# A change to a kernel

A Trainium2 kernel in raw Bass. Each change is traced through the code before it is run; then its result is given, and at the end why.

## The inputs

From the reference program:

~~~python
kernel_name = 'mk_dlrm_tower_d1_rec_r8_184d38'
~~~

The reference program's inputs, by name, type and shape:

~~~text
dense_ctx: float32 [1024, 16]
ids: int32 [1024, 39]
tbl_0: float32 [1000, 16]
tbl_1: float32 [1000, 16]
tbl_2: float32 [1250, 16]
tbl_3: float32 [125000, 16]
tbl_4: float32 [1000, 16]
tbl_5: float32 [125000, 16]
tbl_6: float32 [12500, 16]
tbl_7: float32 [1250, 16]
tbl_8: float32 [125000, 16]
tbl_9: float32 [1000, 16]
tbl_10: float32 [1250, 16]
tbl_11: float32 [12500, 16]
tbl_12: float32 [12500, 16]
tbl_13: float32 [125000, 16]
tbl_14: float32 [12500, 16]
tbl_15: float32 [12500, 16]
tbl_16: float32 [1250, 16]
tbl_17: float32 [1250, 16]
tbl_18: float32 [1000, 16]
tbl_19: float32 [1250, 16]
tbl_20: float32 [12500, 16]
tbl_21: float32 [12500, 16]
tbl_22: float32 [1250, 16]
tbl_23: float32 [12500, 16]
tbl_24: float32 [1250, 16]
tbl_25: float32 [1000, 16]
tbl_26: float32 [1000, 16]
tbl_27: float32 [125000, 16]
tbl_28: float32 [125000, 16]
tbl_29: float32 [125000, 16]
tbl_30: float32 [1000, 16]
tbl_31: float32 [12500, 16]
tbl_32: float32 [125000, 16]
tbl_33: float32 [12500, 16]
tbl_34: float32 [1250, 16]
tbl_35: float32 [125000, 16]
tbl_36: float32 [12500, 16]
tbl_37: float32 [125000, 16]
tbl_38: float32 [1250, 16]
W_top1: float32 [272, 512]
b_top1: float32 [512]
W_top2: float32 [512, 256]
b_top2: float32 [256]
W_top3: float32 [256, 1]
L0_rec_W0: float32 [1521, 128]
L0_rec_W1: float32 [2496, 128]
L0_rec_W2: float32 [2496, 128]
L0_rec_b0: float32 [128]
L0_rec_b1: float32 [128]
L0_rec_b2: float32 [128]
~~~

## The kernel

This version passes the check below. Lines that stand in the diff are not repeated here, as marked.

~~~python
from contextlib import ExitStack
import numpy as np
import concourse.bass as bass
from concourse import mybir
F32 = mybir.dt.float32
F32R = mybir.dt.float32r
I32 = mybir.dt.int32
U32 = mybir.dt.uint32
ALU = mybir.AluOpType
ACT = mybir.ActivationFunctionType
AX = mybir.AxisListType
P = 128
# ... lines 13 to 25 stand in the diff
RJ, RN = 4, 16
PAIR_TILES = QI * RJ
# ... lines 28 to 34 stand in the diff
SPLIT_OPS = ((0,), (0, 1), (0, 1))
PLAIN_OPS = ((1,), (2, 3, 4), (2, 3, 4))
ORDER = ((1, 0), (2, 0, 3, 1, 4), (2, 0, 3, 1, 4))
PLAIN_RING, SPLIT_RING, ACC_RING = 4, 2, 4
SPLIT_TILE = (0, 4, 12)
SPLIT_TILES = 20
class Chunk:
    def __init__(self, g, k, first=None):
        self.g, self.k = g, k
        self.c = K * g + k
        self.edge = self.c if isinstance(self.c, int) else None
        self.like = Chunk(first, k) if first is not None else self
def count_before(sizes, layer, chunk):
    a, b, c = sizes
    step = chunk.c + layer - 2
    if chunk.edge is None or 0 <= chunk.edge + layer - 2 <= CHUNKS - 3:
        return 2 * a + b + (a + b + c) * step + (0, a, a + b)[layer]
    if step < 0:
        return (step + 2) * a + (0, a, 0)[layer]
    full = 2 * a + b + (a + b + c) * (CHUNKS - 2)
    return full + (step - (CHUNKS - 2)) * (b + c) + (0, 0, b if step == CHUNKS - 2 else 0)[layer]
def plain_no(layer, chunk, op):
    return count_before([len(x) for x in PLAIN_OPS], layer, chunk) + PLAIN_OPS[layer].index(op)
def split_no(layer, chunk, op):
# ... lines 59 to 65 stand in the diff
            return ctx.enter_context(nc.sbuf_tensor(name, shape, dt))
        def ps(name, shape):
# ... lines 68 to 74 stand in the diff
        ws = sb("ws", [P, 2, SPLIT_TILES, S], F32R)
        wt1 = sb("wt1", [P, 2, M1])
        wt1d = sb("wt1d", [DENSE, M1])
        wt2 = sb("wt2", [P, T1, M2])
        wt3 = sb("wt3", [P, T2])
        bias = sb("bias", [P, 3])
        bt1 = sb("bt1", [P, T1])
        bt2 = sb("bt2", [P, T2])
        dense_y = sb("dense_y", [33, BATCH])
# ... lines 84 to 92 stand in the diff
        hb = [sb(f"hb{n}", [P, RJ, N]) for n in (1, 2)]
        zp = sb("zp", [P, PLAIN_RING, 4, N])
        zs = sb("zs", [P, SPLIT_RING, 4, N])
        zh = sb("zh", [P, SPLIT_RING, 4, N], F32R)
        zl = sb("zl", [P, SPLIT_RING, 4, N], F32R)
# ... lines 98 to 109 stand in the diff
        wp_loaded = sem("wp_loaded")
        small_loaded = sem("small_loaded")
        w0_folded = sem("w0_folded")
# ... lines 113 to 122 stand in the diff
        l0_loaded = sem("l0_loaded")
        xa_loaded = [sem(f"xa_loaded{i}") for i in range(2)]
        hb_loaded = [sem(f"hb{n}_loaded") for n in (1, 2)]
        plain_ready = sem("plain_ready")
        plain_used = sem("plain_used")
        split_product = sem("split_product")
        high_ready = sem("high_ready")
        split_ready = sem("split_ready")
        split_used = sem("split_used")
# ... lines 132 to 138 stand in the diff
        h1_ready = sem("h1_ready")
        mlp2_done = sem("mlp2_done")
        h2_ready = sem("h2_ready")
        mlp3_done = sem("mlp3_done")
# ... lines 143 to 155 stand in the diff
        SMALL = [(wt1, "wt1"), (wt1d, "wt1d"), (wt2, "wt2"), (wt3, "wt3"), (bias, "bias"), (bt1, "bt1"),
# ... lines 157 to 162 stand in the diff
        def _(sp):
            sp.dma_start(raw[0], flat(io["w0a"][:, 0:4])).then_inc(w_loaded, 16)
            sp.dma_start(flat(wp0[:]), flat(io["w0a"][:, 4:7])).then_inc(w_loaded, 16)
            sp.dma_start(w0b, flat(io["w0b"])).then_inc(w_loaded, 16)
            for n in (1, 2):
                sp.dma_start(raw[n], flat(io[f"w{n}"][:, 0:8])).then_inc(w_loaded, 16)
                sp.dma_start(wp12[n - 1][:], io[f"w{n}"][:, 8:]).then_inc(wp_loaded, 16)
# ... lines 170 to 176 stand in the diff
                    sp.dma_start(ly[FP * c:FP * (c + 1)],
                                 window(x_rows[x.g, x.k, c:c + 1], [[N, FP], [ROT * N, 4], [1, N]])
                                 ).then_inc(l0_loaded, 16)
            def load_xa(x, i):
                sp.dma_start(xa[:, x.k % 2, i], window(x_rows[x.g, x.k, i:i + 1], [[0, RN], [QI * N, QN], [1, N]])
# ... lines 182 to 188 stand in the diff
                sp.wait_ge(plain_ready, plain_no(layer, x, op) + 1)
            def step(now, after):
                x0, x1, x2 = now
                n0, n1, n2 = after
                if n0:
                    used(0, x0, 1)
                    load_l0(n0)
                if n1:
                    used(1, x1, QI - 1)
                    load_hb(1, n1)
                    for op, free in ((2, (0, 2)), (3, (1, 3)), (4, (4,))):
                        if x2:
                            used(2, x2, op)
# ... lines 202 to 246 stand in the diff
            dve.wait_ge(w_loaded, 16 * 5)
            nc.vector.tensor_tensor(raw[0], raw[0], w0b[:, 0:4 * S], ALU.add).then_inc(w0_folded, 1)
            nc.vector.tensor_tensor(flat(wp0[:]), flat(wp0[:]), w0b[:, 4 * S:], ALU.add).then_inc(w0_folded, 1)
            for layer in range(3):
                rows = ROWS0 if layer == 0 else P
                tiles = slice(SPLIT_TILE[layer], SPLIT_TILE[layer] + (4 if layer == 0 else 8))
                dve.wait_ge(w_high, layer + 1)
                nc.vector.tensor_tensor(flat(ws[0:rows, 1, tiles]), raw[layer],
                                        flat(ws[0:rows, 0, tiles]).bitcast(F32), ALU.subtract).then_inc(w_low, 1)
            dve.wait_ge(w_low, 3)
# ... lines 257 to 264 stand in the diff
                n = plain_no(layer, x, op)
                if x.edge is None or n >= PLAIN_RING:
                    dve.wait_ge(plain_used, n - PLAIN_RING + 1)
                a, b = operands(layer, x, op)
                out = z_slot(zp, plain_no(layer, x.like, op) % PLAIN_RING, layer, TILES0[1] if layer == 0 else 4)
                nc.vector.tensor_tensor(out, a, b, ALU.mult).then_inc(plain_ready, 1)
            def split(layer, x, op):
                n = split_no(layer, x, op)
                if x.edge is None or n >= SPLIT_RING:
                    dve.wait_ge(split_ready, n - SPLIT_RING + 1)
                a, b = operands(layer, x, op)
                out = z_slot(zs, split_no(layer, x.like, op) % SPLIT_RING, layer)
                nc.vector.tensor_tensor(out, a, b, ALU.mult).then_inc(split_product, 1)
            def low(layer, x, op):
                n = split_no(layer, x.like, op) % SPLIT_RING
# ... lines 280 to 300 stand in the diff
                    split(0, x0, 0)
                    plain(0, x0, 1)
                if x1:
                    dve.wait_ge(xa_loaded[x1.k % 2], 16 * QI * (2 * x1.g + x1.k // 2 + 1))
                    dve.wait_ge(hb_loaded[0], 16 * (x1.c + 1))
                    split(1, x1, 0)
# ... lines 307 to 321 stand in the diff
                    split(2, x2, 0)
                    plain(2, x2, 2)
                    split(2, x2, 1)
                    low(2, x2, 0)
                    plain(2, x2, 3)
                    low(2, x2, 1)
                    plain(2, x2, 4)
            for c in (-2, -1, 0):
# ... lines 330 to 348 stand in the diff
                a = acc_no(layer, x)
                out = acc[acc_no(layer, x.like) % ACC_RING][:]
                for op in ops:
                    first, final = op == ORDER[layer][0], op == ORDER[layer][-1]
                    if first and (x.edge is None or a >= ACC_RING):
                        pe.wait_ge(acc_copied, a - ACC_RING + 1)
                    tiles = TILES0[op] if layer == 0 else RJ
                    if op in PLAIN_OPS[layer]:
                        pe.wait_ge(plain_ready, plain_no(layer, x, op) + 1)
                        slot = plain_no(layer, x.like, op) % PLAIN_RING
                        w = wp0 if layer == 0 else wp12[layer - 1]
                        t0 = 0 if layer == 0 else RJ * (op - 2)
                        passes = [(w[:, t0 + j, :], zp[0:rows, slot, j, :]) for j in range(tiles)]
                        used = plain_used
                    else:
                        pe.wait_ge(split_ready, split_no(layer, x, op) + 1)
                        slot = split_no(layer, x.like, op) % SPLIT_RING
                        t0 = SPLIT_TILE[layer] + RJ * op
                        passes = []
                        for j in range(tiles):
                            high, low = ws[0:rows, 0, t0 + j, :], ws[0:rows, 1, t0 + j, :]
                            zhj, zlj = zh[0:rows, slot, j, :], zl[0:rows, slot, j, :]
                            passes += [(low, zhj), (high, zlj), (high, zhj)]
                        used = split_used
                    for n, (w, z) in enumerate(passes):
                        last = nc.tensor.matmul(out, w, z, start=(first and n == 0),
# ... lines 375 to 386 stand in the diff
            def mlp2(g):
                pe.wait_ge(h1_ready, g + 1)
                for t in range(T2):
                    for s in range(T1):
                        last = nc.tensor.matmul(h2_ps[:, t, :], wt2[:, s, t * P:(t + 1) * P], h1[:, s, :],
                                                start=(s == 0), stop=(s == T1 - 1))
                last.then_inc(mlp2_done, 1)
            def mlp3(g):
                pe.wait_ge(h2_ready, g + 1)
                for s in range(T2):
# ... lines 397 to 414 stand in the diff
                    layer_ops(2, x2, ORDER[2][:2])
                    if group_done is not None:
                        mlp2(group_done)
                    layer_ops(2, x2, ORDER[2][2:3])
# ... lines 419 to 440 stand in the diff
        @block.scalar
        def _(act):
            def high(layer, x, op):
                n = split_no(layer, x, op)
                slot = split_no(layer, x.like, op) % SPLIT_RING
                rows = ROWS0 if layer == 0 else P
                if x.edge is None or n >= SPLIT_RING:
# ... lines 448 to 462 stand in the diff
            def hidden(layer, x, src, rows):
                n = count_before([1, 1, 0], layer, x)
                relu(hst[rows, :], src[rows, :], layer).then_inc(h_copied, 1)
                act.wait_ge(h_copied, n + 1)
                act.dma_start(h_rows[layer][x.g, x.k], hst[rows, :]).then_inc(h_stored[layer], 16)
            low_rows, high_rows = slice(0, H), slice(H, S)
            def out0(x):
                act.wait_ge(split_used, split_no(0, x, 0) + 1)
                src = acc[acc_no(0, x.like) % ACC_RING]
                if x.edge == 1:
# ... lines 473 to 479 stand in the diff
                src = acc[acc_no(1, x.like) % ACC_RING]
                hidden(1, x, src, high_rows)
                relu(r01[low_rows, x.k, :], src[low_rows, :], 1).then_inc(acc_copied, 1)
            def out2(x):
                act.wait_ge(plain_used, plain_no(2, x, QI - 1) + 1)
                relu(r2[:, x.k, :], acc[acc_no(2, x.like) % ACC_RING][:], 2).then_inc(acc_copied, 1)
            def mlp1(g):
                act.wait_ge(mlp1_done, g + 1)
                for t in range(T1):
                    last = nc.scalar.activation(h1[:, t, :], h1_ps[:, t, :], ACT.Relu, bias=bt1[:, t:t + 1])
                last.then_inc(h1_ready, 1)
            def mlp2(g):
                act.wait_ge(mlp2_done, g + 1)
                for t in range(T2):
                    last = nc.scalar.activation(h2[:, t, :], h2_ps[:, t, :], ACT.Relu, bias=bt2[:, t:t + 1])
                last.then_inc(h2_ready, 1)
# ... lines 496 to 507 stand in the diff
                    out2(before2)
                if x1:
# ... lines 510 to 524 stand in the diff
                    mlp3(group_done)
            act.wait_ge(w_loaded, 16 * 5)
            act.wait_ge(w0_folded, 1)
            for layer in range(3):
                rows = ROWS0 if layer == 0 else P
# ... lines 530 to 546 stand in the diff
            act.wait_ge(y_ready, GROUPS)
            act.dma_start(io["out"], y).then_inc(y_stored, 16)
            act.wait_ge(y_stored, 16)
def tile_rows0(W):
    Wp = np.zeros((FP, FP, S), W.dtype)
    Wp[:FIELDS, :FIELDS] = W.reshape(FIELDS, FIELDS, S)
    ab, ba = np.zeros((2, ROWS0, sum(TILES0), S), W.dtype)
    t = 0
    for u, tiles in enumerate(TILES0):
        for v in range(4 - tiles, 4):
            for c in range(ROT):
                for f in range(FP):
                    a, b = (f + FAR * u) % FP, (f + ROT * v + c) % FP
                    ab[FP * c + f, t] = Wp[a, b]
                    if (a - b) % FP not in (0, FP // 2):
                        ba[FP * c + f, t] = Wp[b, a]
            t += 1
    return ab, ba
def tile_rows12(W, maps):
    Wp = np.zeros((QN * QI, H, S), W.dtype)
    Wp[:FIELDS] = W.reshape(FIELDS, H, S)[:, :, maps]
    return Wp.reshape(QN, QI, RN, RJ, S).transpose(2, 0, 1, 3, 4).reshape(P, PAIR_TILES, S)
def kernel(**inputs):
    import concourse.bacc as bacc
    from concourse.bass_utils import run_bass_kernel_spmd
    a = {name: np.asarray(v) for name, v in inputs.items()}
# ... lines 573 to 580 stand in the diff
        "wt1": np.stack([np.concatenate([top1[H:S], top1[0:H]]), top1[S:2 * S]], axis=1),
        "wt1d": top1[2 * S:],
        "wt2": a["W_top2"].reshape(T1, P, M2).transpose(1, 0, 2),
        "wt3": a["W_top3"].reshape(T2, P).T,
        "bias": np.stack([a["L0_rec_b0"], a["L0_rec_b1"][direct_first], a["L0_rec_b2"]], axis=1),
        "bt1": a["b_top1"].reshape(T1, P).T,
# ... lines 587 to 598 stand in the diff
~~~

## The check

Each version is built for the chip and then run in the instruction-level simulator with its race detector on. The run must end, and the outputs must be finite and agree with the reference within bounds. A version can fail by a data race, a semaphore race, a deadlock, NaN or inf, wrong values, a read of memory that it has not written, or a refusal by the build. The simulator fills memory that was never written with NaN and refuses most reads of bytes that still belong to an earlier tile. The race detector takes semaphore waits and drains, with what follows from them, as order. Queue order serves between TensorE's matmuls and transposes, except in the row-tile case below; on another engine it does not order a compute instruction's write after an earlier compute instruction's read, whatever the distance. It also counts as data races, when nothing orders them, two engines on one PSUM bank and 32-partition quadrant, reads included; two matmuls from different row tiles of one tiling mode into one bank and quadrant; and two Pool instructions in which different Q7 cores both read or both write the same 16 partitions, the cores being counted from each operand's start partition. A wait on an engine's compute instruction covers its earlier compute instructions. Most reads of SBUF or PSUM bytes last written under another tensor's name are refused, padding included.

## Change 1, to the kernel above

~~~diff
--- before.py
+++ after.py
@@ -13,13 +13,15 @@
 FIELDS = 39
 FP = 40
 D = 16
-XGF = 72
 BATCH = 1024
 GROUPS = BATCH // P
 K = 4
 CHUNKS = GROUPS * K
-DK = D // K
-N = DK * P
+B = P // K
+N = D * B
+E = P // B
+GATHERS = FP // E
+HALF = GATHERS // 2 * D
 S = 128
 H = 64
 QI, QN = 5, 8
@@ -28,7 +30,7 @@
 ROT, ROWS0 = 3, 3 * FP
 FAR = 23
 TILES0 = (4, 3)
-DOUBLE = 2 * FP
+AGAIN = 25
 M1, M2 = 512, 256
 T1, T2 = M1 // P, M2 // P
 DENSE = 16
@@ -59,7 +61,7 @@
     return count_before([len(x) for x in SPLIT_OPS], layer, chunk) + SPLIT_OPS[layer].index(op)
 def acc_no(layer, chunk):
     return count_before([1, 1, 1], layer, chunk)
-def build(nc, io, tables):
+def build(nc, io):
     ctx = ExitStack()
     with ctx:
         def sb(name, shape, dt=F32):
@@ -68,7 +70,7 @@
             return ctx.enter_context(nc.psum_tensor(name, shape, F32))
         def sem(name):
             return ctx.enter_context(nc.semaphore(name))
-        x_rows = nc.dram_tensor("x_rows", (GROUPS, K, DOUBLE, N), F32).ap()
+        x_rows = nc.dram_tensor("x_rows", (GROUPS, K, FP + AGAIN, N), F32).ap()
         h_rows = [nc.dram_tensor(f"h{n}_rows", (GROUPS, K, H, N), F32).ap() for n in (1, 2)]
         wp0 = sb("wp0", [ROWS0, TILES0[1], S])
         wp12 = [sb(f"wp{n}", [P, RJ * len(PLAIN_OPS[n]), S]) for n in (1, 2)]
@@ -84,9 +86,11 @@
         dense = dense_y[0:DENSE, :]
         y = dense_y[32:33, :]
         ident = sb("ident", [P, P])
-        ids = sb("ids", [P, FIELDS], I32)
-        xg = sb("xg", [P, XGF, D])
-        xt = sb("xt", [FP, 2, N])
+        ids = sb("ids", [P, K, GATHERS], I32)
+        table_start = sb("table_start", [P, GATHERS], I32)
+        index = sb("index", [P, K, GATHERS], I32)
+        xg = sb("xg", [P, K, GATHERS, D])
+        xt = sb("xt", [HALF, 2, 2, E, B])
         lx = sb("lx", [ROWS0, 2, N])
         ly = sb("ly", [ROWS0, 4, N])
         xa = sb("xa", [P, 2, QI, N])
@@ -98,12 +102,12 @@
         hst = sb("hst", [P, N])
         r01 = sb("r01", [P, K, N])
         r2 = sb("r2", [P, K, N])
-        sum01 = sb("sum01", [P, 2, P])
-        sum2 = sb("sum2", [P, P])
+        sum01 = sb("sum01", [P, K, B])
+        sum2 = sb("sum2", [P, K, B])
         h1 = sb("h1", [P, T1, P])
         h2 = sb("h2", [P, T2, P])
         acc = [ps(f"acc{k}", [P, N]) for k in range(ACC_RING)]
-        xt_ps = [ps(f"xt_ps{i}", [P, N]) for i in range(2)]
+        xt_ps = [ps(f"xt_ps{i}", [P, 2, P]) for i in range(2)]
         h1_ps = ps("h1_ps", [P, T1, P])
         h2_ps = ps("h2_ps", [P, 4, P])
         w_loaded = sem("w_loaded")
@@ -113,10 +117,11 @@
         w_high = sem("w_high")
         w_low = sem("w_low")
         ident_zeroed = sem("ident_zeroed")
-        pad_zeroed = sem("pad_zeroed")
         ident_made = sem("ident_made")
         ids_loaded = sem("ids_loaded")
-        gathered = sem("gathered")
+        starts_loaded = sem("starts_loaded")
+        index_ready = sem("index_ready")
+        gathered = [sem(f"gathered{k}") for k in range(K)]
         x_transposed = sem("x_transposed")
         xt_copied = sem("xt_copied")
         x_stored = [sem(f"x_stored{i}") for i in range(2)]
@@ -132,7 +137,6 @@
         acc_copied = sem("acc_copied")
         h_copied = sem("h_copied")
         h_stored = [sem(f"h{n}_stored") for n in (1, 2)]
-        r01_halved = sem("r01_halved")
         r01_summed = sem("r01_summed")
         r2_summed = sem("r2_summed")
         mlp1_done = sem("mlp1_done")
@@ -143,13 +147,14 @@
         y_ready = sem("y_ready")
         y_stored = sem("y_stored")
         block = ctx.enter_context(nc.Block())
-        def steps_of(g, j, first=None):
-            f = 0 if first is None else first
-            return [Chunk(g + (j + ahead) // K, (j + ahead) % K, None if first is None else f + (j + ahead) // K)
-                    for ahead in (2, 1, 0)]
+        def loop_chunk(g, j):
+            return Chunk(g + j // K, j % K, j // K)
+        def loop_step(g, j):
+            return [loop_chunk(g, j + ahead) for ahead in (2, 1, 0)]
+        def edge_chunk(c):
+            return Chunk(c // K, c % K) if 0 <= c < CHUNKS else None
         def edge_step(c):
-            return [Chunk(x // K, x % K) if 0 <= x < CHUNKS else None for x in (c + 2, c + 1, c)]
-        LAST = CHUNKS - 1
+            return [edge_chunk(x) for x in (c + 2, c + 1, c)]
         AFTER_LOOP = range(K * (GROUPS - 1) + 1, CHUNKS)
         def window(view, steps):
             return bass.AP(view.tensor, view.offset, steps)
@@ -157,6 +162,11 @@
                  (bt2, "bt2"), (dense, "dense")]
         def flat(ap):
             return ap.rearrange("p a s -> p (a s)")
+        STORES = 4
+        def l0_operands(x):
+            return (r2[0:ROWS0, 0:2, :], hb[1][0:ROWS0]) if x.edge == 1 else (lx[:], ly[:])
+        def hb_of(layer, x):
+            return hb[0] if x.edge == CHUNKS - 1 else hb[layer - 1]
         raw = [zp[0:ROWS0, 2, 0, 0:4 * S], flat(zp[:, 0])[:, 0:8 * S], flat(zp[:, 1])[:, 0:8 * S]]
         w0b = flat(zp[0:ROWS0, 3])[:, 0:7 * S]
         @block.sync
@@ -170,7 +180,8 @@
             for dst, name in SMALL:
                 sp.dma_start(dst[:] if dst is not dense else dst, io[name]).then_inc(small_loaded, 16)
             def load_l0(x):
-                sp.wait_ge(x_stored[x.k % 2], 32 * (2 * x.g + x.k // 2 + 1))
+                sp.wait_ge(x_stored[x.k % 2], STORES * 16 * (2 * x.g + x.k // 2 + 1))
+                lx, ly = l0_operands(x)
                 for c in range(ROT):
                     sp.dma_start(lx[FP * c:FP * (c + 1)],
                                  window(x_rows[x.g, x.k], [[N, FP], [FAR * N, 2], [1, N]])).then_inc(l0_loaded, 16)
@@ -182,7 +193,7 @@
                              ).then_inc(xa_loaded[x.k % 2], 16)
             def load_hb(layer, x):
                 sp.wait_ge(h_stored[layer - 1], 16 * (x.c + 1))
-                sp.dma_start(hb[layer - 1][:], window(h_rows[layer - 1][x.g, x.k],
+                sp.dma_start(hb_of(layer, x)[:], window(h_rows[layer - 1][x.g, x.k],
                                                       [[RJ * N, RN], [0, QN], [1, RJ * N]])
                              ).then_inc(hb_loaded[layer - 1], 16)
             def used(layer, x, op):
@@ -202,45 +213,57 @@
                         for i in free:
                             load_xa(n1, i)
                 if n2:
-                    if x2:
+                    if x2 and n2.edge != CHUNKS - 1:
                         used(2, x2, QI - 1)
+                    elif n2.edge == CHUNKS - 1:
+                        used(1, x1, QI - 1)
                     load_hb(2, n2)
             c0, c1 = Chunk(0, 0), Chunk(0, 1)
             load_l0(c0)
             for i in range(QI):
                 load_xa(c0, i)
-            used(0, c0, 1)
             load_l0(c1)
             load_hb(1, c0)
             step(edge_step(-1), edge_step(0))
             step(edge_step(0), edge_step(1))
             with sp.Fori(0, GROUPS - 1) as g:
                 for j in range(1, K + 1):
-                    step(steps_of(g, j, 0), steps_of(g, j + 1, 0))
+                    step(loop_step(g, j), loop_step(g, j + 1))
             for c in AFTER_LOOP:
                 step(edge_step(c), edge_step(c + 1))
         @block.gpsimd
         def _(pool):
             def load_ids(g):
                 pool.dma_start(ids[:], io["ids"][g]).then_inc(ids_loaded, 16)
+            def make_index():
+                nc.gpsimd.tensor_tensor(index[:], ids[:], table_start[:].unsqueeze(1).to_broadcast([P, K, GATHERS]),
+                                        ALU.add).then_inc(index_ready, 1)
             def gather():
-                for f in range(FIELDS):
-                    nc.gpsimd.indirect_dma_start(
-                        xg[:, f, :], None, tables[f],
-                        bass.IndirectOffsetOnAxis(ids[:, f:f + 1].bitcast(U32), 0)).then_inc(gathered, 16)
+                for k in range(K):
+                    for m in range(GATHERS):
+                        nc.gpsimd.indirect_dma_start(
+                            xg[:, k, m, :], None, io["table"],
+                            bass.IndirectOffsetOnAxis(index[:, k, m:m + 1].bitcast(U32), 0)
+                        ).then_inc(gathered[k], 16)
             load_ids(0)
+            pool.dma_start(table_start[:], io["table_start"]).then_inc(starts_loaded, 16)
             nc.gpsimd.memset(ident[:], 0.0).then_inc(ident_zeroed, 1)
-            nc.gpsimd.memset(xg[:, FIELDS:, :], 0.0).then_inc(pad_zeroed, 1)
             pool.wait_ge(ident_zeroed, 1)
             nc.gpsimd.affine_select(out=ident[:], in_=ident[:], compare_op=ALU.not_equal, fill=1.0, base=0,
                                     pattern=[[-1, P]], channel_multiplier=1).then_inc(ident_made, 1)
+            pool.wait_ge(starts_loaded, 16)
             pool.wait_ge(ids_loaded, 16)
+            make_index()
+            pool.wait_ge(index_ready, 1)
             with pool.Fori(0, GROUPS - 1) as g:
                 gather()
-                pool.wait_ge(gathered, 16 * FIELDS * (g + 1))
                 load_ids(g + 1)
+                for k in range(K):
+                    pool.wait_ge(gathered[k], 16 * GATHERS * (g + 1))
+                pool.wait_ge(ids_loaded, 16 * (g + 2))
+                make_index()
+                pool.wait_ge(index_ready, g + 2)
                 pool.wait_ge(x_transposed, K * (g + 1))
-                pool.wait_ge(ids_loaded, 16 * (g + 2))
             gather()
         @block.vector
         def _(dve):
@@ -257,8 +280,9 @@
             def operands(layer, x, op):
                 if layer == 0:
                     tiles = TILES0[op]
+                    lx, ly = l0_operands(x)
                     return (lx[:, op:op + 1, :].to_broadcast([ROWS0, tiles, N]), ly[:, 4 - tiles:4, :])
-                return xa[:, x.k % 2, op:op + 1, :].to_broadcast([P, RJ, N]), hb[layer - 1][:]
+                return xa[:, x.k % 2, op:op + 1, :].to_broadcast([P, RJ, N]), hb_of(layer, x)[:]
             def z_slot(ring, n, layer, tiles=4):
                 return ring[0:ROWS0 if layer == 0 else P, n, 0:tiles, :]
             def plain(layer, x, op):
@@ -280,21 +304,17 @@
                 dve.wait_ge(high_ready, split_no(layer, x, op) + 1)
                 nc.vector.tensor_tensor(z_slot(zl, n, layer), z_slot(zs, n, layer),
                                         z_slot(zh, n, layer).bitcast(F32), ALU.subtract).then_inc(split_ready, 1)
-            def sum_positions(out, r, done):
-                nc.vector.tensor_reduce(out, r.rearrange("p k (d b) -> p b (k d)", b=P), AX.X,
+            def sum_positions(out, r, x, count, done):
+                chunks = slice(x.k + 1 - count, x.k + 1)
+                nc.vector.tensor_reduce(out[:, chunks], r[:, chunks].rearrange("p k (d b) -> p k b d", b=B), AX.X,
                                         ALU.add).then_inc(done, 1)
-            def half01(x):
-                half = x.k // 2
+            def pair01(x):
                 dve.wait_ge(acc_copied, acc_no(1, x) + 1)
-                sum_positions(sum01[:, half, :], r01[:, x.k - 1:x.k + 1], r01_halved)
-                if half:
-                    dve.wait_ge(r01_halved, 2 * (x.g + 1))
-                    nc.vector.tensor_tensor(sum01[:, 1, :], sum01[:, 0, :], sum01[:, 1, :],
-                                            ALU.add).then_inc(r01_summed, 1)
-            def all2(x):
+                sum_positions(sum01, r01, x, 2, r01_summed)
+            def sum_last2(x, count=2):
                 dve.wait_ge(acc_copied, acc_no(2, x) + 1)
-                sum_positions(sum2[:], r2[:], r2_summed)
-            def step(now, odd=False, group_done=None):
+                sum_positions(sum2, r2, x, count, r2_summed)
+            def step(now, odd=False, before2=None):
                 x0, x1, x2 = now
                 if x0:
                     dve.wait_ge(l0_loaded, 16 * 2 * ROT * (x0.c + 1))
@@ -307,15 +327,15 @@
                 if x0:
                     low(0, x0, 0)
                 if odd:
-                    half01(x2)
+                    pair01(x2)
                 if x1:
                     plain(1, x1, 2)
                     split(1, x1, 1)
                     low(1, x1, 0)
                     plain(1, x1, 3)
                     low(1, x1, 1)
-                    if group_done:
-                        all2(group_done)
+                    if before2 and not odd:
+                        sum_last2(before2)
                     plain(1, x1, 4)
                 if x2:
                     dve.wait_ge(hb_loaded[1], 16 * (x2.c + 1))
@@ -330,19 +350,21 @@
                 step(edge_step(c))
             with dve.Fori(0, GROUPS - 1) as g:
                 for j in range(1, K + 1):
-                    step(steps_of(g, j, 0), odd=j % 2 == 1, group_done=Chunk(g, K - 1, 0) if j == K else None)
+                    step(loop_step(g, j), odd=j % 2 == 1, before2=loop_chunk(g, j - 1))
             for c in AFTER_LOOP:
-                step(edge_step(c), odd=c % 2 == 1)
-            all2(Chunk(GROUPS - 1, K - 1))
+                step(edge_step(c), odd=c % 2 == 1, before2=edge_chunk(c - 1))
+            for c in (CHUNKS - 2, CHUNKS - 1):
+                sum_last2(edge_chunk(c), 1)
         @block.tensor
         def _(pe):
-            def transpose(g, k):
-                pe.wait_ge(gathered, 16 * FIELDS * (g + 1))
-                if k >= 2 or not isinstance(g, int):
-                    pe.wait_ge(xt_copied, K * g + k - 1)
-                for d in range(DK):
-                    last = nc.tensor.transpose(xt_ps[k % 2][0:XGF, d * P:(d + 1) * P], xg[:, :, k * DK + d],
-                                               ident[:])
+            def transpose(x):
+                pe.wait_ge(gathered[x.k], 16 * GATHERS * (x.g + 1))
+                if x.edge is None or x.edge >= 2:
+                    pe.wait_ge(xt_copied, x.c - 1)
+                columns = xg[:, x.k].rearrange("p m d -> p (m d)")
+                for half in range(2):
+                    last = nc.tensor.transpose(xt_ps[x.k % 2][0:HALF, half, :],
+                                               columns[:, half * HALF:(half + 1) * HALF], ident[:])
                 last.then_inc(x_transposed, 1)
             def layer_ops(layer, x, ops):
                 rows = ROWS0 if layer == 0 else P
@@ -375,12 +397,12 @@
                                                 stop=(final and n == len(passes) - 1))
                     last.then_inc(used, 1)
             def mlp1(g):
-                pe.wait_ge(r01_summed, g + 1)
-                pe.wait_ge(r2_summed, g + 1)
+                pe.wait_ge(r01_summed, 2 * (g + 1))
+                pe.wait_ge(r2_summed, 2 * (g + 1) + (1 if isinstance(g, int) else 0))
                 for t in range(T1):
                     m = slice(t * P, (t + 1) * P)
-                    nc.tensor.matmul(h1_ps[:, t, :], wt1[:, 0, m], sum01[:, 1, :], start=True, stop=False)
-                    nc.tensor.matmul(h1_ps[:, t, :], wt1[:, 1, m], sum2[:], start=False, stop=False)
+                    nc.tensor.matmul(h1_ps[:, t, :], wt1[:, 0, m], flat(sum01[:]), start=True, stop=False)
+                    nc.tensor.matmul(h1_ps[:, t, :], wt1[:, 1, m], flat(sum2[:]), start=False, stop=False)
                     last = nc.tensor.matmul(h1_ps[:, t, :], wt1d[:, m], dense[:, bass.ds(g * P, P)],
                                             start=False, stop=True)
                 last.then_inc(mlp1_done, 1)
@@ -397,18 +419,14 @@
                     last = nc.tensor.matmul(h2_ps[0:1, 2, :], wt3[:, s:s + 1], h2[:, s, :],
                                             start=(s == 0), stop=(s == T2 - 1))
                 last.then_inc(mlp3_done, 1)
-            def step(now, j=0, next_group=None, group_done=None):
+            def step(now, ahead, group_done=None):
                 x0, x1, x2 = now
-                if next_group is not None and j <= 2:
-                    transpose(next_group, 0 if j == 1 else 3)
                 if x0:
                     layer_ops(0, x0, ORDER[0])
-                if next_group is not None and j == 1:
-                    transpose(next_group, 1)
+                if ahead:
+                    transpose(ahead)
                 if x1:
                     layer_ops(1, x1, ORDER[1])
-                if next_group is not None and j == 1:
-                    transpose(next_group, 2)
                 if group_done is not None:
                     mlp1(group_done)
                 if x2:
@@ -419,22 +437,20 @@
                     if group_done is not None:
                         mlp3(group_done)
                     layer_ops(2, x2, ORDER[2][3:])
-            pe.wait_ge(pad_zeroed, 1)
             pe.wait_ge(ident_made, 1)
-            for k in range(K):
-                transpose(0, k)
+            transpose(edge_chunk(0))
+            transpose(edge_chunk(1))
             pe.wait_ge(w0_folded, 2)
             pe.wait_ge(w_low, 3)
             pe.wait_ge(wp_loaded, 32)
             pe.wait_ge(small_loaded, 16 * len(SMALL))
             for c in (-2, -1, 0):
-                step(edge_step(c))
+                step(edge_step(c), edge_chunk(c + 3) if c > -2 else None)
             with pe.Fori(0, GROUPS - 1) as g:
                 for j in range(1, K + 1):
-                    step(steps_of(g, j, 0), j, next_group=g + 1 if j <= 2 else None,
-                         group_done=g if j == K else None)
+                    step(loop_step(g, j), loop_chunk(g, j + 3), group_done=g if j == K else None)
             for c in AFTER_LOOP:
-                step(edge_step(c))
+                step(edge_step(c), edge_chunk(c + 3))
             mlp1(GROUPS - 1)
             mlp2(GROUPS - 1)
             mlp3(GROUPS - 1)
@@ -448,15 +464,16 @@
                     act.wait_ge(split_used, n - SPLIT_RING + 1)
                 act.wait_ge(split_product, n + 1)
                 nc.scalar.copy(zh[0:rows, slot], zs[0:rows, slot]).then_inc(high_ready, 1)
-            def copy_xt(g, k):
-                if k >= 2 or not isinstance(g, int):
-                    act.wait_ge(x_stored[k % 2], 32 * (2 * g + k // 2))
-                act.wait_ge(x_transposed, K * g + k + 1)
-                nc.scalar.copy(xt[:, k % 2, :], xt_ps[k % 2][0:FP, :]).then_inc(xt_copied, 1)
-                act.wait_ge(xt_copied, K * g + k + 1)
-                for copy in range(2):
-                    act.dma_start(x_rows[g, k, FP * copy:FP * (copy + 1)], xt[:, k % 2, :]
-                                  ).then_inc(x_stored[k % 2], 16)
+            def copy_xt(x):
+                if x.edge is None or x.edge >= 2:
+                    act.wait_ge(x_stored[x.k % 2], STORES * 16 * (2 * x.g + x.k // 2))
+                act.wait_ge(x_transposed, x.c + 1)
+                nc.scalar.copy(xt[:, x.k % 2], xt_ps[x.k % 2][0:HALF]).then_inc(xt_copied, 1)
+                act.wait_ge(xt_copied, x.c + 1)
+                for start, half, es in ((0, 0, E), (0, 1, E), (FP, 0, 3), (FP, 1, 2)):
+                    row = start + half * GATHERS // 2
+                    act.dma_start(window(x_rows[x.g, x.k, row:row + 1], [[B, HALF], [GATHERS * N, es], [1, B]]),
+                                  xt[:, x.k % 2, half, 0:es]).then_inc(x_stored[x.k % 2], 16)
             def relu(out, in_, col):
                 rows = slice(out.start_partition(), out.start_partition() + out.shape[0])
                 return nc.scalar.activation(out, in_, ACT.Relu, bias=bias[rows, col:col + 1])
@@ -473,7 +490,7 @@
                     act.wait_ge(h_stored[0], 16)
                 hidden(0, x, src, low_rows)
                 if x.k % 2 == 0 and (x.edge is None or x.edge >= K):
-                    act.wait_ge(r01_halved, 2 * x.g + x.k // 2 - 1)
+                    act.wait_ge(r01_summed, 2 * x.g + x.k // 2 - 1)
                 relu(r01[high_rows, x.k, :], src[high_rows, :], 0).then_inc(acc_copied, 1)
             def out1(x):
                 act.wait_ge(plain_used, plain_no(1, x, QI - 1) + 1)
@@ -496,12 +513,10 @@
             def mlp3(g):
                 act.wait_ge(mlp3_done, g + 1)
                 nc.scalar.copy(y[:, bass.ds(g * P, P)], h2_ps[0:1, 2, :]).then_inc(y_ready, 1)
-            def step(now, before2=None, j=0, next_group=None, group_done=None):
+            def step(now, ahead, before2=None, group_done=None):
                 x0, x1, x2 = now
                 if x0:
                     high(0, x0, 0)
-                if next_group is not None and j <= 2:
-                    copy_xt(next_group, 0 if j == 1 else 3)
                 if x1:
                     high(1, x1, 0)
                 if before2:
@@ -510,15 +525,13 @@
                     high(1, x1, 1)
                 if x0:
                     out0(x0)
-                if next_group is not None and j == 1:
-                    copy_xt(next_group, 1)
+                if ahead:
+                    copy_xt(ahead)
                 if x2:
                     high(2, x2, 0)
                     high(2, x2, 1)
                 if x1:
                     out1(x1)
-                if next_group is not None and j == 1:
-                    copy_xt(next_group, 2)
                 if group_done is not None:
                     mlp1(group_done)
                     mlp2(group_done)
@@ -530,17 +543,17 @@
                 tiles = slice(SPLIT_TILE[layer], SPLIT_TILE[layer] + (4 if layer == 0 else 8))
                 nc.scalar.copy(flat(ws[0:rows, 0, tiles]), raw[layer]).then_inc(w_high, 1)
             act.wait_ge(small_loaded, 16 * len(SMALL))
-            for k in range(K):
-                copy_xt(0, k)
+            copy_xt(edge_chunk(0))
+            copy_xt(edge_chunk(1))
             for c in (-2, -1, 0):
-                step(edge_step(c))
+                step(edge_step(c), edge_chunk(c + 3) if c > -2 else None)
             with act.Fori(0, GROUPS - 1) as g:
                 for j in range(1, K + 1):
-                    step(steps_of(g, j, 0), Chunk(g, j - 1, 0), j, next_group=g + 1 if j <= 2 else None,
+                    step(loop_step(g, j), loop_chunk(g, j + 3), loop_chunk(g, j - 1),
                          group_done=g if j == K else None)
             for c in AFTER_LOOP:
-                step(edge_step(c), edge_step(c - 1)[2])
-            out2(Chunk(GROUPS - 1, K - 1))
+                step(edge_step(c), edge_chunk(c + 3), edge_chunk(c - 1))
+            out2(edge_chunk(CHUNKS - 1))
             mlp1(GROUPS - 1)
             mlp2(GROUPS - 1)
             mlp3(GROUPS - 1)
@@ -573,8 +586,13 @@
     direct_first = np.r_[H:S, 0:H]
     w0a, w0b = tile_rows0(a["L0_rec_W0"])
     top1 = a["W_top1"]
+    tables = [a[f"tbl_{f}"] for f in range(FIELDS)]
+    starts = np.cumsum([0, *(len(t) for t in tables)]).astype(np.int32)
     arrays = {
-        "ids": a["ids"].reshape(GROUPS, P, FIELDS),
+        "ids": np.pad(a["ids"], ((0, 0), (0, FP - FIELDS))).reshape(GROUPS, K, B, E, GATHERS)
+                 .transpose(0, 3, 2, 1, 4).reshape(GROUPS, P, K, GATHERS),
+        "table_start": np.repeat(starts.reshape(E, GATHERS), B, axis=0),
+        "table": np.concatenate([*tables, np.zeros((1, D), tables[0].dtype)]),
         "w0a": w0a, "w0b": w0b,
         "w1": tile_rows12(a["L0_rec_W1"], direct_first),
         "w2": tile_rows12(a["L0_rec_W2"], np.arange(S)),
@@ -587,12 +605,11 @@
         "bt2": a["b_top2"].reshape(T2, P).T,
         "dense": a["dense_ctx"].T,
     }
-    arrays |= {f"tbl_{f}": a[f"tbl_{f}"] for f in range(FIELDS)}
     arrays = {name: np.ascontiguousarray(v) for name, v in arrays.items()}
     nc = bacc.Bacc("TRN2", target_bir_lowering=False, num_devices=1)
     io = {name: nc.dram_tensor("in_" + name, v.shape, mybir.dt.from_np(v.dtype), kind="ExternalInput").ap()
           for name, v in arrays.items()}
     io["out"] = nc.dram_tensor("out_y", (1, BATCH), F32, kind="ExternalOutput").ap()
-    build(nc, io, [io[f"tbl_{f}"] for f in range(FIELDS)])
+    build(nc, io)
     r = run_bass_kernel_spmd(nc, [{"in_" + name: v for name, v in arrays.items()}], core_ids=[0])
     return r.results[0]["out_y"].reshape(BATCH, 1)
~~~

### Trace

1. Hunks in order.
- Constants: B=32, N=512, E=4, GATHERS=10, HALF=80, AGAIN=25; XGF, DK and DOUBLE go.
- x_rows: 65 rows per chunk. ids, table_start, index, xg, xt, sum01 and sum2 get new shapes; xt_ps becomes [P,2,P].
- Semaphores: pad_zeroed and r01_halved go; starts_loaded, index_ready and four gathered come.
- Helpers: loop_chunk, edge_chunk, l0_operands, hb_of, STORES.
- SP: load_l0 targets, hb targets, startup without `used(0, c0, 1)`.
- Pool: index add, 40 gathers per group.
- DVE: l0 operands, pair sums, r2 sums in twos.
- PE: two transposes per chunk, three chunks ahead; mlp1 waits.
- ACT: copy_xt with four stores; r01 wait.
- Host: one concatenated table, permuted ids.

2. Host and Pool. ids become (g, e, b, k, m), so partition e*32+b holds field e*10+m of batch k*32+b. `starts` has 40 entries; field 39 has id 0 and start equal to the total, which is the appended zero row. The add has all three operands I32; the Trainium skill states that such a GpSimd add is exact. `load_ids(g + 1)` rewrites ids after index_ready has been waited for. index is rewritten only after all four `gathered[k]` reach 160*(g+1), and xg only after x_transposed reaches 4*(g+1). Each gathered wait takes the full total outstanding, so a mix of increments does no harm. Closed by `pool.wait_ge(gathered[k], 16 * GATHERS * (g + 1))`.

3. Transpose and store. Input is [128,80] and output [80,128], twice. Partition q=m'*16+d is stored at row*512+q*32, which is field row+m', position d*32+b; step 5120 per e is ten rows. The four stores cover rows 0..39 and then 40..44, 50..54, 60..64, 45..49 and 55..59, so rows 0..64 are all written. Highest reads: lx 39+23=62, ly 2+9+39=50, xa 4+35=39. All inside. x_stored adds 64 per chunk, and each parity waits for its previous chunk before reuse. The copy's output has dims [80,2,4,32] against [80,2,128]; 256 contiguous elements each. Whether the builder demands equal dims is not printed.

4. xt_ps shrinks from 2 KiB to 1 KiB per partition. Could both share a bank? In steady state `layer_ops(0, x0)` before `transpose(ahead)` needs the data of chunk x0, whose copy from xt_ps is done, so even a shared bank would be ordered. At startup transpose(1) and the copy of chunk 0 are unordered. If psum_tensor packs, that pair collides; if it gives each tensor a bank, it does not. The printed lines do not settle it.

5. Sums. `pair01` runs at odd steps for k=1 and 3: 14 in the loop, plus steps 29 and 31, 16 in all, which equals 2*(7+1). r2 sums: steps 2, 4, ..., 28 give 14, step 30 gives 15, the two single ones give 17; mlp1(7) asks for 16+1. Layout (k, b) flattened is batch order in the group. Overwriting sum01 at step 4g+5 while mlp1(g) reads it? The preceding `low(0, x0, 0)` waits for high_ready; that ACT copy waited for split_used of layer 2 op 0 at step 4g+4, issued on PE after mlp1(g). Closed. r01: for c=4 the wait is 2-1=1, the pair holding chunks 0 and 1. Closed.

6. Last chunk's hb. Layer 2 of chunk 31 loads into hb[0] after `used(1, x1, QI - 1)` with x1=31, so the layer-1 reads are over. Could its hb_loaded[1] increment meet the DVE wait for chunk 30 (496)? The load needs h_stored[1] at 512, from ACT's out1(31). In ACT's step 30 `high(2, x2, 0)` comes before out1 and waits for the product of split(2, 30, 0), which DVE issues after its hb_loaded[1] wait. So the chunk-30 wait has been passed before that load starts. Closed by `act.wait_ge(split_product, n + 1)`.

7. Chunk 1's borrowed buffers. lx is r2[0:120,0:2] and ly is hb[1][0:120]; shapes [120,2,512] and [120,4,512] fit. r2 is first overwritten by out2(0), which waits for plain_used of layer 2, later on DVE than chunk 1's layer-0 reads. hb[1] is overwritten by load_hb(2, chunk 0), after `used(0, x0, 1)` with x0=1 and after h_stored[1]. The data are safe on that side.

8. What went with the removed wait? Startup on SP is now:
`load_l0(c0)`, five `load_xa(c0, i)`, `load_l0(c1)`, `load_hb(1, c0)`.
load_l0 issues six DMAs, each `.then_inc(l0_loaded, 16)`, so chunk 0 contributes 96 and chunk 1 another 96 on the one semaphore. DVE's first wait is `dve.wait_ge(l0_loaded, 16 * 2 * ROT * (x0.c + 1))`, which is 96 for chunk 0. Formerly `used(0, c0, 1)` held chunk 1's loads until DVE had passed that wait and produced plain 0.

9. Does another wait hold them? load_l0(c1) waits only for `x_stored[1]` at 64. That comes from ACT's copy_xt(1), done in ACT's startup directly after copy_xt(0); it needs transpose(1) and gathered[1]. None of these depends on DVE or on l0_loaded. The load_xa calls between carry xa_loaded and wait for nothing that chunk 0's l0 loads produce. So twelve DMAs can be outstanding on l0_loaded while DVE waits for 96.

10. Could SP queue order save it? The Trainium skill's DMA page says completion is not FIFO per issuing engine, and that two DMAs in flight on one semaphore can let a wait for the earlier pass on the later's partial increments. Here 96 can be made up of some of chunk 1's increments while part of chunk 0's lx or ly has not landed. Separate buffers for chunk 1 remove the overwrite, not the shared count. From chunk 2 on, `used(0, x0, 1)` with x0=1 restores order: that instruction follows DVE's wait for 192.

11. Remaining: xg, xt and the sums shrink, so SBUF space falls. loop_chunk's like gives ring slots as before: 28 plains per loop trip mod 4, 20 splits mod 2 and 12 accumulators mod 4 are all zero. No cycle appears: gathers of group g+1 need chunk 4g+3 transposed at PE step 4g, before chunk 4g+4 is asked for.

12. Weighing. The shared l0_loaded count at startup lacks an ordering on every schedule and is met at DVE's first layer-0 wait. The xt_ps bank question rests on an unseen allocator and ranks below it. Values and counts elsewhere hold. The forecast is a semaphore race on l0_loaded, between the loads of chunks 0 and 1.

Verdict before the run: it fails with a semaphore race (chance of passing: 17 in 100).

### Result

The version failed with a semaphore race.

~~~text
SemaphoreRace: SP (I-80) increments semaphore 119:l0_loaded from 96 to 112 and is not ordered after DVE (I-748)'s wait for it >= 96, which can be met by SP (I-68) (incremented it to 16), SP (I-69) (incremented it to 32), SP (I-70) (incremented it to 48), SP (I-71) (incremented it to 64), SP (I-72) (incremented it to 80), SP (I-73) (incremented it to 96) and also by SP (I-69) (incremented it to 32), SP (I-70) (incremented it to 48), SP (I-71) (incremented it to 64), SP (I-72) (incremented it to 80), SP (I-73) (incremented it to 96) and this update: on hardware the wait may pass after either.
~~~

## Trying a fix

Step 8 found it: I-68 to I-73 are chunk 0's six loads, I-80 is chunk 1's first increment, to 112, and DVE's I-748 waits for 96. A semaphore per chunk parity separates the counts and keeps the early load, which restoring the wait would lose.

~~~diff
--- before.py
+++ after.py
@@ -126,5 +126,5 @@
         xt_copied = sem("xt_copied")
         x_stored = [sem(f"x_stored{i}") for i in range(2)]
-        l0_loaded = sem("l0_loaded")
+        l0_loaded = [sem(f"l0_loaded{i}") for i in range(2)]
         xa_loaded = [sem(f"xa_loaded{i}") for i in range(2)]
         hb_loaded = [sem(f"hb{n}_loaded") for n in (1, 2)]
@@ -185,8 +185,9 @@
                 for c in range(ROT):
                     sp.dma_start(lx[FP * c:FP * (c + 1)],
-                                 window(x_rows[x.g, x.k], [[N, FP], [FAR * N, 2], [1, N]])).then_inc(l0_loaded, 16)
+                                 window(x_rows[x.g, x.k], [[N, FP], [FAR * N, 2], [1, N]])
+                                 ).then_inc(l0_loaded[x.k % 2], 16)
                     sp.dma_start(ly[FP * c:FP * (c + 1)],
                                  window(x_rows[x.g, x.k, c:c + 1], [[N, FP], [ROT * N, 4], [1, N]])
-                                 ).then_inc(l0_loaded, 16)
+                                 ).then_inc(l0_loaded[x.k % 2], 16)
             def load_xa(x, i):
                 sp.dma_start(xa[:, x.k % 2, i], window(x_rows[x.g, x.k, i:i + 1], [[0, RN], [QI * N, QN], [1, N]])
@@ -318,5 +319,5 @@
                 x0, x1, x2 = now
                 if x0:
-                    dve.wait_ge(l0_loaded, 16 * 2 * ROT * (x0.c + 1))
+                    dve.wait_ge(l0_loaded[x0.k % 2], 16 * 2 * ROT * (2 * x0.g + x0.k // 2 + 1))
                     split(0, x0, 0)
                     plain(0, x0, 1)
~~~

Chunks 0 and 1 now count on different semaphores. Chunk 2 next raises the even one, after `used(0, x0, 1)` for chunk 1, which follows DVE's first wait; later chunks are held likewise. Each parity reaches 96 per chunk, so the counts agree, at the price of one semaphore. The main risk is a hidden second fault, above all the two 1 KiB xt_ps tensors sharing a PSUM bank at startup. Chance of passing: 76 in 100.

The patched version passed the check.

The run confirms that the split count closes the race and that no second fault shows in the check, the xt_ps banks included; the patched version was not run on a chip. The patch cures the fault: chunk 1's loads can no longer fill chunk 0's count. It keeps the early load and the borrowed buffers, adds no wait, and costs one semaphore.

## Why change 1 failed

A wait for a count of DMA increments is safe from an increment that it did not count only when that increment is ordered after the wait or after the increments that it counted. In the kernel before the change, `used(0, c0, 1)` gave the first order, through plain_ready, which DVE raises only after its first layer-0 wait.

The Trainium skill's DMA page states the rule for two DMAs in flight on one semaphore: the earlier wait can pass on the later's increments, seen on trn2 as stale data. A chip could therefore multiply lx or ly before they land.

The trace in hindsight. The forecast was right, and steps 8 to 10 decided it. One sentence of step 9 is false: it says that nothing behind copy_xt(1) depends on DVE, but ACT's startup reaches copy_xt only after `act.wait_ge(w0_folded, 1)`, which DVE raises. The conclusion stands, because DVE raises w0_folded before it comes to its l0_loaded wait, so chunk 1's loads are still not held behind that wait. Step 11's "the sums shrink" holds of sum01 only: sum2 keeps 128 elements per partition, and nothing in the forecast rests on it.

Step 4 left the xt_ps bank doubt to an unseen allocator; the patched version leaves xt_ps alone and passes, so the check has no objection there. The same pass settles step 3's doubt whether the builder accepts the copy's unequal dims.

To carry over. When a wait is removed so that a later load can run ahead into other buffers, check whether both loads still increment one semaphore and, if they do, whether the later increments are still ordered after the wait for the earlier count or after the increments that it counts: separate buffers do not separate the count that the first load's consumer waits on.
